# A change to a kernel

A Trainium2 kernel in raw Bass. Each change is traced through the code before it is run; then its result is given, and at the end why.

## The inputs

The reference program's inputs, by name, type and shape:

~~~text
x: float32 [16, 128, 256]
ctx_2048: float32 [16, 128, 256]
mask_BxSxS2_ff0: float32 [16, 128, 128]
g_xattn: float32 [4]
g_ffn: float32 [4]
L0_xattn_Wq: float32 [512, 256]
L0_xattn_Wk: float32 [256, 64]
L0_xattn_Wv: float32 [256, 64]
L0_xattn_Wsk: float32 [256, 64]
L0_xattn_Wsv: float32 [256, 64]
L0_xattn_Wo: float32 [256, 256]
L0_ffn_router_w: float32 [8, 256]
L0_ffn_w1: float32 [8, 256, 128]
L0_ffn_w2: float32 [8, 256, 128]
L0_ffn_w3: float32 [8, 128, 256]
L1_xattn_gamma: float32 []
L1_ffn_gate_w: float32 [8, 256]
L1_ffn_expert_w: float32 [8, 256, 256]
L1_ffn_expert_b: float32 [8, 256]
L2_xattn_wq: float32 [256, 256]
L2_xattn_bq: float32 [256]
L2_xattn_wk: float32 [256, 256]
L2_xattn_bk: float32 [256]
L2_xattn_wv: float32 [256, 256]
L2_xattn_bv: float32 [256]
L2_xattn_wo: float32 [256, 256]
L2_xattn_bo: float32 [256]
L2_ffn_factors: float32 [8, 256, 256]
L2_ffn_bias: float32 [256]
L3_ffn_w12: float32 [8, 256, 256]
L3_ffn_w3: float32 [8, 256, 128]
L3_ffn_router_w: float32 [8, 256]
L3_ffn_expert_bias: float32 [8]
L3_ffn_sw1: float32 [1024, 256]
L3_ffn_sw2: float32 [1024, 256]
L3_ffn_sw3: float32 [256, 1024]
~~~

## The kernel

This version passes the check below. Parts that the changes do not touch are left out, as marked.

~~~python
import numpy as np
from contextlib import ExitStack
import concourse.bass as bass
from concourse import mybir
F32 = mybir.dt.float32
BF16 = mybir.dt.bfloat16
F32R = mybir.dt.float32r
U32 = mybir.dt.uint32
ALU = mybir.AluOpType
ACT = mybir.ActivationFunctionType
AX = mybir.AxisListType
NB = 16
T = 128
C = 256
# ... lines 15 to 35 left out
    def __init__(self, sem, per, credit=0, base=0):
        self.sem, self.per, self.credit = sem, per, base + credit
        self.given = credit
    def at(self, item, k):
        return item * self.per + (k + self.credit)
def bass_program(nc, a, out, n_stages=8):
    ctx = ExitStack()
    with ctx:
        def sb(name, shape, dt=F32):
            return ctx.enter_context(nc.sbuf_tensor(name, shape, dt))
        def sem(name):
            return ctx.enter_context(nc.semaphore(name))
# ... lines 48 to 50 left out
        def bank(n, k=1):
            return psum[:, 512 * n:512 * (n + k)]
        x = sb("x", [128, NB, C])
        ident = sb("ident", [128, 128])
        identb = sb("identb", [128, 128], BF16)
        gates = sb("gates", [128, 9])
        loaded_x = [sem("loaded_x0"), sem("loaded_x1")]
        loaded_later = sem("loaded_later")
        loaded_c = sem("loaded_c")
        gates_ready = sem("gates_ready")
        x_done = Flag(sem("x_done"), 1)
        stats = sb("stats", [128, 4, 6])
        mv = sb("mv", [128, 4, 2])
        veps = sb("veps", [128, 4, 1])
        rstd = sb("rstd", [128, 4, 1])
        minus_half = sb("minus_half", [128, 1])
        xn = sb("xn", [128, 2, 2, C])
# ... lines 68 to 76 left out
        ext0 = sb("ext0", [128, 6144], BF16)
# ... lines 78 to 83 left out
        PT = sb("PT", [128, 12 * 512])
# ... lines 85 to 96 left out
        rden = sb("rden", [128, 512])
        bc_sb = sb("bc_sb", [128, 512])
# ... lines 99 to 124 left out
        dl = sb("dl", [128, 2, 1])
        th = sb("th", [128, 2, 8])
        wk = sb("wk", [128, 2, 2])
        den = sb("den", [128, 2, 1])
        oh = sb("oh", [128, 2, 2, TOP_E])
# ... lines 130 to 136 stand in the diff
        v_raw = sb("v_raw", [128, 2, 2 * 128])
# ... lines 138 to 145 stand in the diff
        gg = sb("gg", [128, 1])
        cnat = sb("cnat", [128, 2, C])
# ... lines 148 to 164 left out
        q_tmp = sb("q_tmp", [128, C])
# ... lines 166 to 181 left out
        def over(at, name, shape, dt=F32):
# ... lines 183 to 194 left out
        hTf = over(rden_at, "hTf", [128, 4, 2 * T])
        parts_at = here()
# ... lines 197 to 203 stand in the diff
        eb_split = Flag(sem("eb_split"), 5, 1)
        factors = PT[:, 2048:6144]
        fsum_ready = sem("fsum_ready")
        escr = nc.dram_tensor("escr", (3, TOP_E * C), BF16, kind="Internal").ap()
        kscr = nc.dram_tensor("kscr", (NB, 3, 128, C), BF16, kind="Internal").ap()
        qscr = nc.dram_tensor("qscr", (2, 3, 128, C), BF16, kind="Internal").ap()
# ... lines 210 to 215 left out
        def stage_flags(s, names, n_items=NB):
            for n, per, credit in names:
                count = NB // 2 if n[-1] in "01" else NB if (n, per, credit) in LN else n_items
                if (n, credit) not in shared:
                    shared[n, credit] = [sem(n + (f"_{credit}" if credit else "")), 0]
                entry = shared[n, credit]
                f[s, n] = Flag(entry[0], per, credit, entry[1])
                entry[1] += per * count
        given = set()
        def give(eng, keys):
            for key in keys:
                fl = f.get(key)
                if fl and fl.given and (key[1], fl.given) not in given:
                    given.add((key[1], fl.given))
                    eng.sem_inc(fl.sem, fl.given)
        LN = [("stats", 1, 0), ("mv", 1, 0), ("veps", 1, 0), ("rstd", 1, 0), ("xn", 1, 0)]
# ... lines 232 to 238 left out
        def ff_flags(s):
# ... lines 240 to 250 left out
            if s in (1, 7):
# ... lines 252 to 261 stand in the diff
                             ("mxT_psum", 1, 0), ("mxT", 1, 0), ("st", 1, 0), ("p", 2, 2), ("pv", 1, 0), ("pvc", 1, 0), ("pvT", 1, 0), ("rden", 1, 0), ("on", 1, 0),
                             ("oquant", 6, 0), ("oT_psum", 1, 0), ("oT", 1, 0), ("y", 1, 0), ("fin", 2, 0)])
        ff_flags(5)
        stage_flags(6, LN + [("w7_raw0", 16, 0), ("w7_raw1", 16, 0), ("w7_high", 1, 0), ("w7_low", 1, 0), ("ctx_loaded0", 16, 0), ("ctx_loaded1", 16, 0), ("rows_loaded0", 16, 0), ("rows_loaded1", 16, 0), ("s_psum", 1, 0), ("s", 1, 0), ("y", 1, 0)])
        ff_flags(7)
        ends[0] = (x_done.sem, NB)
# ... lines 268 to 270 left out
        for n, s in enumerate((2, 4, 6)):
            ends[s] = (x_done.sem, NB * (n + 2))
        block = ctx.enter_context(nc.Block())
        def plain(eng):
            eng.sem_inc(waited, 1)
# ... lines 276 to 286 left out
        def ln_stats(s, dve, b, slot, i4):
            F = lambda n: f[s, n]
            nc.vector.bn_stats(stats[:, i4], x[:, b]).then_inc(F("stats").sem, 1)
            dve.wait_ge(F("stats").sem, F("stats").at(b, 1))
            plain(dve)
            nc.vector.bn_aggr(mv[:, i4], stats[:, i4]).then_inc(F("mv").sem, 1)
        def ln_apply(s, dve, b, i4, out_):
            F = lambda n: f[s, n]
            dve.wait_ge(F("rstd").sem, F("rstd").at(b, 1))
            nc.vector.tensor_scalar(out_, x[:, b], mv[:, i4, 0:1], rstd[:, i4], ALU.subtract, ALU.mult).then_inc(F("xn").sem, 1)
        def rstd_step(st, pool):
            F = lambda n: f[st, n]
            def rs(b, s):
                pool.wait_ge(F("mv").sem, F("mv").at(b, 1))
                plain(pool)
                nc.gpsimd.tensor_scalar(veps[:, s], mv[:, s, 1:2], EPS_LN, None, ALU.add).then_inc(F("veps").sem, 1)
                pool.wait_ge(F("veps").sem, F("veps").at(b, 1))
                nc.gpsimd.tensor_tensor(rstd[:, s], veps[:, s], minus_half[:], ALU.pow).then_inc(F("rstd").sem, 1)
            return rs
        def pool_stage(st, pool):
            rs = rstd_step(st, pool)
# ... lines 308 to 311 left out
        def split3(V, eng, src, dst, res, fl, item, k0=0):
# ... lines 313 to 323 left out
        def pipeline(eng, first, body, last, ahead=1, n_items=NB):
            first()
            body(None, 0, ahead, 0, ahead // 2, 0)
            loops = (n_items - 1 - ahead) // 2
# ... lines 328 to 344 left out
        def s0_dve(dve):
            F = lambda n: f[0, n]
            V = nc.vector
            def wait(n, b, k):
                dve.wait_ge(F(n).sem, F(n).at(b, k))
# ... lines 350 to 365 left out
            def normalise(p):
                wait("pvT", p, 1)
                pv = bank(2).rearrange("p (m w) -> p m w", w=32)
                V.reciprocal(rden[:, 0:32].rearrange("p (m u) -> p m u", u=2), pv[:, :, 16:18]).then_inc(F("rden").sem, 1)
                wait("rden", p, 1)
                V.tensor_tensor(o_n[:].rearrange("p q h -> p (q h)").rearrange("p (m u d) -> p m u d", u=2, d=D0),
                                pv[:, :, 0:16].rearrange("p m (u d) -> p m u d", u=2),
                                rden[:, 0:32].rearrange("p (m u) -> p m u", u=2).unsqueeze(3).to_broadcast([128, 16, 2, D0]), ALU.mult).then_inc(F("on").sem, 1)
# ... lines 374 to 376 left out
            def maxima(b, k):
                fill = SCORE_FILLS[k]
                w, m, u0 = QUERY_WINDOWS[fill[0][0]][1], len(fill), 4 * fill[0][0] + fill[0][1]
                wait("sq", b, k + 1)
                src = bank(4, 2).rearrange("p (e c) -> p e c", e=2)[:, :, 0:m * w].rearrange("p e (j w) -> p e j w", w=w)
                V.tensor_reduce(mx0[:, u0:u0 + m].rearrange("p j e -> p e j"), src, axis=AX.X, op=ALU.max, negate=True).then_inc(F("mx").sem, 1)
# ... lines 383 to 386 left out
            def body(i, s, half_i):
                pp, b, n, m = i - 2, i, i + 1, i + 2
# ... lines 389 to 416 left out
                    V.tensor_copy(mxq0[:].rearrange("p b q -> p (b q)"), bank(4).bitcast(BF16)[:, 0:512]).then_inc(F("mxT").sem, 1)
# ... lines 418 to 421 left out
            def wait(n, b, k):
                act.wait_ge(F(n).sem, F(n).at(b, k))
# ... lines 424 to 462 left out
            def wait(n, b, k):
                pe.wait_ge(F(n).sem, F(n).at(b, k))
# ... lines 465 to 510 left out
                t.then_inc(F("sq").sem, 1)
# ... lines 512 to 528 left out
                t.then_inc(F("st").sem, 1)
# ... lines 530 to 596 left out
                    values(p, 1 - s, VALUE_TILES[2:6]).then_inc(F("pv").sem, 1)
# ... lines 598 to 604 left out
                    t.then_inc(F("mxT_psum").sem, 1)
# ... lines 606 to 612 left out
            def wait(n, b, k):
                pool.wait_ge(F(n).sem, F(n).at(b, k))
                plain(pool)
# ... lines 616 to 645 left out
            def body(i, s, half_i):
                b, n, m = i, i + 1, i + 2
                if among(m):
                    rs(m, s)
                if among(n):
                    k_split(n, 1 - s)
                if among(b):
                    place_values(b, s)
                    context(b, s, half_i)
# ... lines 655 to 659 left out
        def quant(dve, src, dst, sc, tmp, fl, item, k0, amax_done=False):
# ... lines 661 to 719 left out
                nc.vector.bn_aggr(mv[:, 2 * s + u], stats[:, 2 * s + u]).then_inc(F("mv").sem, 1)
# ... lines 721 to 725 left out
            pe.wait_ge(F("xn").sem, F("xn").at(2 * p + 1, 1))
# ... lines 727 to 852 left out
            def first():
                ff_front_pe(st, pe, 0, 0)
                router_pe(st, pe, 0, 0)
# ... lines 856 to 885 left out
            def first():
                if st == 1:
                    act.wait_ge(w_loaded[1], 16)
                    split_weights(0)
                    split_weights(1)
                ff_front_act(st, act, 0, 0)
                router_act(st, act, 0)
# ... lines 893 to 909 left out
        def glu_dve(st, dve):
# ... lines 911 to 925 left out
            def add(b, s, i):
                acc = F("acc")
                dve.wait_ge(F("y").sem, F("y").at(b, i + 1))
                if i > 0:
                    dve.wait_ge(acc.sem, acc.at(b, i))
                for u in range(2):
                    t = V.scalar_tensor_tensor(x[:, 2 * b + u], bank(4 + i % 2)[:, C * u:C * (u + 1)], cw[:, s, u, i:i + 1], x[:, 2 * b + u], ALU.mult, ALU.add)
                t.then_inc(acc.sem, 1)
            def first():
                ff_front_dve(st, dve, 0, 0)
                if st == 1:
                    split_weights(0)
                low_x(st, dve, 0, 0)
                if st == 1:
                    split_weights(1)
                for k in range(ROUTE_STEPS[st]):
                    router_step(st, dve, 0, 0, k)
# ... lines 943 to 984 left out
        def s3_pe(pe):
            F = lambda n: f[3, n]
            MM = nc.tensor.matmul
            def first():
                ff_front_pe(3, pe, 0, 0)
                router_pe(3, pe, 0, 0)
# ... lines 991 to 1012 left out
        def s3_act(act):
# ... lines 1014 to 1016 left out
            def first():
                for j in range(4):
                    if j == 1:
                        front(0, 0)
                    nc.scalar.copy(w3h[:, :, 512 * j:512 * (j + 1)], w3e[:, :, 512 * j:512 * (j + 1)]).then_inc(w3_high, 1)
            pipeline(act, first, lambda p, b, n, s, turn, turn_b: front(n, 1 - s) if n is not None else None, lambda p, s: None, n_items=NB // 2)
        def s3_dve(dve):
# ... lines 1024 to 1028 left out
            def first():
                ff_front_dve(3, dve, 0, 0)
                split_weights(0)
                low_x(3, dve, 0, 0)
                for k in range(ROUTE_STEPS[3]):
                    router_step(3, dve, 0, 0, k)
                for j in range(1, 4):
                    split_weights(j)
            def body(p, b, n, s, turn, turn_b):
# ... lines 1038 to 1041 left out
                for j in range(4):
                    dve.wait_ge(F("y").sem, F("y").at(b, j + 1))
                    for e in range(2):
                        for u in range(2):
# ... lines 1046 to 1048 left out
                            nc.vector.scalar_tensor_tensor(x[:, 2 * b + u], bank(2 + 2 * (j % 2) + u)[:, C * e:C * (e + 1)], cw[:, s, u, 2 * j + e:2 * j + e + 1],
                                                           x[:, 2 * b + u], ALU.mult, ALU.add).then_inc(acc.sem, 1)
# ... lines 1051 to 1061 left out
            def body(p, b, n, s, turn, turn_b):
                pe.wait_ge(F("xnT").sem, F("xnT").at(b, 1))
                if n is not None:
                    ff_front_pe(5, pe, n, 1 - s)
                pe.wait_ge(F("acc").sem, F("acc").at(b, -1))
                for u in range(2):
                    for c in range(NC):
                        t = nc.tensor.matmul(bank(2 + s)[:, C * u:C * (u + 1)], xnT[:, s, c, T * u:T * (u + 1)], fsum[:, c], start=(c == 0), stop=(c == NC - 1))
                t.then_inc(F("y").sem, 1)
# ... lines 1071 to 1075 left out
        def s5_dve(dve):
            F = lambda n: f[5, n]
            V = nc.vector
            def first():
                ff_front_dve(5, dve, 0, 0)
                ff_front_dve(5, dve, 1, 1)
            def body(p, b, n, s, turn, turn_b):
                xs = x[:, bass.ds(2 * b, 2)]
                V.tensor_tensor(xs, xs, fb[:].unsqueeze(1).to_broadcast([128, 2, C]), ALU.add).then_inc(F("bias").sem, 1)
# ... lines 1085 to 1087 left out
                dve.wait_ge(F("bias").sem, F("bias").at(b, 1))
                dve.wait_ge(F("y").sem, F("y").at(b, 1))
# ... lines 1090 to 1137 stand in the diff
            P.memset(tail[:, 0:816], 0.0).then_inc(v2_ready, 1)
# ... lines 1139 to 1264 stand in the diff
                sp.dma_start(ctxT[:, s], a["ctxT"][:, b]).then_inc(F(f"ctx_loaded{s}").sem, 16)
                sp.dma_start(msk[:, s, 0], a["mask"][:, b]).then_inc(F(f"msk_loaded{s}").sem, 16)
# ... lines 1267 to 1269 left out
            with sp.Fori(0, NB // 2 - 1) as i:
# ... lines 1271 to 1275 left out
        def s4_pool(pool):
            F = lambda n: f[4, n]
            P = nc.gpsimd
            rs = rstd_step(4, pool)
            def split(b, s, turn, wait=True):
                pool.wait_ge(F(f"msk_loaded{s}").sem, F(f"msk_loaded{s}").at(turn, 32))
                plain(pool)
                if wait:
                    pool.wait_ge(F("st").sem, F("st").at(b, -1))
                    plain(pool)
                P.tensor_copy(mskp[:, s, :, 0], msk[:, s]).then_inc(F("msk").sem, 1)
                pool.wait_ge(F("msk").sem, F("msk").at(b, 1))
                P.tensor_tensor(mskp[:, s, :, 1], msk[:, s], mskp[:, s, :, 0].bitcast(F32), ALU.subtract).then_inc(F("msk").sem, 1)
# ... lines 1289 to 1296 left out
        def s4_dve(dve):
            F = lambda n: f[4, n]
            V = nc.vector
            def wait(n, b, k):
                dve.wait_ge(F(n).sem, F(n).at(b, k))
            def quantise(b, s):
                wait("xn", b, 1)
                quant(dve, xn[:, s, 0], qx[:], qsc[:, s], qt_f[:], F("quant"), b, 0)
            def scale(b, s):
# ... lines 1306 to 1315 left out
            def finish(p):
                wait("pvT", p, 1)
                pv = bank(3).rearrange("p (h w) -> p h w", w=32)
                V.reciprocal(rden[:, 0:16].unsqueeze(2), pv[:, :, 16:17]).then_inc(F("rden").sem, 1)
# ... lines 1320 to 1322 left out
                                rden[:, 0:16].rearrange("p (r g) -> p r g", r=4).unsqueeze(3).to_broadcast([128, 4, 4, 16]), ALU.mult).then_inc(F("on").sem, 1)
# ... lines 1324 to 1335 left out
            def first():
                ln_stats(4, dve, 0, None, 0)
                ln_apply(4, dve, 0, 0, xn[:, 0, 0])
                quantise(0, 0)
                scale(0, 0)
# ... lines 1341 to 1345 left out
                    V.tensor_reduce(mx4[:, 8 * k:8 * k + 8], bank(4 + 2 * k, 2).rearrange("p (h l) -> p h l", h=8), axis=AX.X, op=ALU.max, negate=True).then_inc(F("mx").sem, 1)
# ... lines 1347 to 1351 left out
                V.tensor_copy(mxq4[0:48, :], bank(2).bitcast(BF16)[0:48, 0:128]).then_inc(F("mxT").sem, 1)
# ... lines 1353 to 1364 left out
        def s4_act(act):
            F = lambda n: f[4, n]
            A = nc.scalar
            def wait(n, b, k):
                act.wait_ge(F(n).sem, F(n).at(b, k))
# ... lines 1370 to 1382 left out
            def first():
                copy_x(0)
                copy_k(0, 0)
                copy_q(0, 0)
# ... lines 1387 to 1404 left out
        def s4_pe(pe):
            F = lambda n: f[4, n]
            MM = nc.tensor.matmul
            def wait(n, b, k):
                pe.wait_ge(F(n).sem, F(n).at(b, k))
# ... lines 1410 to 1445 left out
                t.then_inc(F("pv").sem, 1)
# ... lines 1447 to 1462 left out
            def first():
                transpose_x(0)
                project(0, 0, 0)
                transpose_q(0)
# ... lines 1467 to 1476 left out
                t.then_inc(F("sq").sem, 1)
# ... lines 1478 to 1484 left out
                nc.tensor.transpose(bank(2).bitcast(BF16)[0:48, 0:128], mxp4[:].rearrange("p r h -> p (r h)"), identb[:]).then_inc(F("mxT_psum").sem, 1)
# ... lines 1486 to 1494 left out
                t.then_inc(F("st").sem, 1)
# ... lines 1496 to 1533 left out
        def s6_dve(dve):
# ... lines 1535 to 1538 left out
            def first():
                norm(0, 0)
                norm(1, 1)
            def body(p, b, n, s, turn, turn_b):
                if n is not None:
                    dve.wait_ge(F("s_psum").sem, F("s_psum").at(b, 1))
                    norm(n, s)
                dve.wait_ge(F("w7_high").sem, F("w7_high").at(b, 1))
                nc.vector.tensor_tensor(w7l[:, bass.ds(b * W7C, W7C)], w7_raw[:, s], w7h[:, bass.ds(b * W7C, W7C)].bitcast(F32), ALU.subtract).then_inc(F("w7_low").sem, 1)
                dve.wait_ge(F("y").sem, F("y").at(b, 1))
                nc.vector.scalar_tensor_tensor(x[:, b], bank(4 + s)[:, 0:C], gates[:, 3:4], x[:, b], ALU.mult, ALU.add).then_inc(x_done.sem, 1)
# ... lines 1550 to 1559 left out
        def s6_pe(pe):
            F = lambda n: f[6, n]
            MM = nc.tensor.matmul
            def scores(b, s, turn):
                pe.wait_ge(F("xn").sem, F("xn").at(b, 1))
                pe.wait_ge(F(f"rows_loaded{s}").sem, F(f"rows_loaded{s}").at(turn, 16))
                for n in range(2):
                    t = MM(bank(2 + s)[:, C * n:C * (n + 1)], xn[:, s, 0, 128 * n:128 * (n + 1)], cnat[:, s], start=True, stop=True)
                t.then_inc(F("s_psum").sem, 1)
            def body(p, b, n, s, turn, turn_b):
                if n is not None:
                    scores(n, 1 - s, turn)
                pe.wait_ge(F(f"ctx_loaded{s}").sem, F(f"ctx_loaded{s}").at(turn_b, 16))
                pe.wait_ge(F("s").sem, F("s").at(b, 1))
                pe.wait_ge(x_done.sem, b + (3 * NB - 1))
# ... lines 1575 to 1581 left out
        def ctx_split(pool, fetch):
            def one(b, u, turn):
                first = isinstance(b, int) and b < 2
                last = isinstance(b, int) and b >= NB - 2
                pool.wait_ge(c_in[u], turn * 16 + 16)
                plain(pool)
                if not first:
                    pool.wait_ge(c_out[u], turn * 16)
                split3(nc.gpsimd, pool, cnat[:, u], lambda n: cparts[:, u, n], cres[:], c_parts, b)
                pool.wait_ge(c_parts.sem, c_parts.at(b, 4))
                pool.dma_start(kscr[b].rearrange("r p n -> p r n"), cparts[:, u]).then_inc(c_out[u], 16)
# ... lines 1593 to 1596 left out
        def _(sp):
# ... lines 1598 to 1602 left out
            sp.dma_start(ext0[:, 0:2400], a["ext0"].bitcast(BF16)).then_inc(loaded_s0, 16)
            sp.dma_start(w0o, a["w0o"]).then_inc(loaded_s0, 16)
            sp.dma_start(x[:, 2:NB], a["x"][:, 2:NB]).then_inc(loaded_x[1], 16)
            sp.dma_start(arena[:, 0:10240], a["w13"]).then_inc(w_loaded[1], 16)
# ... lines 1607 to 1613 stand in the diff
                sp.dma_start(wq_n, a["w4n"].rearrange("p (w o c) -> p w o c", w=2, o=2)).then_inc(w_loaded[4], 16)
            if n_stages > 2:
# ... lines 1616 to 1619 left out
            if n_stages > 3:
# ... lines 1621 to 1629 left out
            for q in range(4):
                if n_stages == 8:
                    sp.wait_ge(f[7, "acc"].sem, f[7, "acc"].at(2 * q + 2, 0))
                else:
                    sp.wait_ge(*ends[n_stages - 1])
# ... lines 1635 to 1637 left out
        def _(act):
# ... lines 1639 to 1645 left out
            A.activation(gates[:, 0:8], gates[:, 0:8], ACT.Tanh).then_inc(gates_ready, 1)
            for s in range(2):
                A.copy(q_parts[:, s, :, 48:64], q_const[:].rearrange("p (h r) -> p h r", h=H0))
                A.copy(k_parts[:, s, :, :, 48:64], k_const[:].rearrange("p (c h r) -> p c h r", c=2, h=HK0)).then_inc(gates_ready, 1)
            give(act, [(2, "p")])
            s0_act(act)
            for s, prog in enumerate((None, lambda: glu_act(1, act), lambda: s2_act(act), lambda: s3_act(act), lambda: s4_act(act),
                                      lambda: s5_act(act), lambda: s6_act(act), lambda: glu_act(7, act))):
                if 0 < s < n_stages:
                    stage_over(act, s)
                    if s == 1:
                        act.wait_ge(loaded_later, LOADS_1)
                    prog()
        @block.vector
        def _(dve):
            V = nc.vector
            V.memset(minus_half[:], -0.5)
            V.memset(v0[:, 0], 0.0)
# ... lines 1664 to 1670 stand in the diff
            dve.wait_ge(zero_ready, 2)
# ... lines 1672 to 1674 left out
            give(dve, [(s, n) for s in (1, 3, 5, 7) for n in ("h", "acc", "lg")])
# ... lines 1676 to 1683 left out
            V.tensor_tensor(gg[:], gates[:, 1:2], gates[:, 8:9], ALU.mult).then_inc(G.sem, 1)
            dve.wait_ge(G.sem, 1)
            s0_dve(dve)
            if n_stages > 1:
                stage_over(dve, 1)
                dve.wait_ge(loaded_later, LOADS_1)
# ... lines 1690 to 1705 left out
            if n_stages > 5:
                stage_over(dve, 5)
                V.tensor_scalar(fb[:], fb[:], gates[:, 6:7], None, ALU.mult).then_inc(G.sem, 1)
# ... lines 1709 to 1717 left out
        def _(pool):
            P = nc.gpsimd
# ... lines 1720 to 1737 left out
            for s in range(1, n_stages):
# ... lines 1739 to 1741 left out
                elif s == 4:
# ... lines 1743 to 1745 left out
                    P.tensor_copy(fsum, fv[:, 0]).then_inc(fsum_ready, 1)
                    for k in range(1, 8):
                        pool.wait_ge(fsum_ready, k)
                        P.tensor_tensor(fsum, fsum, fv[:, k], ALU.add).then_inc(fsum_ready, 1)
# ... lines 1750 to 1756 left out
        def _(pe):
# ... lines 1758 to 1761 left out
            for s, prog in enumerate((None, lambda: glu_pe(1, pe), lambda: (s4_weights_pe(pe) if n_stages > 4 else None, s2_pe(pe)), lambda: s3_pe(pe), lambda: s4_pe(pe),
                                      lambda: s5_pe(pe), lambda: s6_pe(pe), lambda: glu_pe(7, pe))):
                if 0 < s < n_stages:
                    stage_over(pe, s)
                    if s in (1, 3):
                        pe.wait_ge(w_loaded[1], 16)
                        pe.wait_ge(loaded_later, LOADS_1)
# ... lines 1769 to 1774 left out
                    if s == 7:
# ... lines 1776 to 1782 stand in the diff
        return ((u + 0x7FFF + ((u >> 16) & 1)) >> 16).astype(np.uint16)
    def back(bits):
        return (bits.astype(np.uint32) << 16).view(np.float32)
    def chunks(w):
        return np.ascontiguousarray(w.reshape(NC, 128, -1).transpose(1, 0, 2))
    d = {}
    d["x"] = np.ascontiguousarray(inp["x"].transpose(1, 0, 2))
    d["ctxT"] = np.ascontiguousarray(inp["ctx_2048"].reshape(NB, T, NC, 128).transpose(3, 0, 2, 1))
# ... lines 1791 to 1834 left out
    s1, s2 = (inp[n].reshape(8, 128, C).transpose(0, 2, 1) for n in ("L3_ffn_sw1", "L3_ffn_sw2"))
    down = np.concatenate([inp["L3_ffn_w3"].transpose(0, 2, 1), inp["L3_ffn_sw3"].T.reshape(8, 128, C)])
    d["w7"] = np.ascontiguousarray(np.concatenate(units(np.concatenate([w12[:, :, :128], s1]), np.concatenate([w12[:, :, 128:], s2]), down), 1))
    d["wr"] = np.ascontiguousarray(np.stack([chunks(inp[n].T) for n in ("L0_ffn_router_w", "L1_ffn_gate_w", "L3_ffn_router_w")], 1))
    d["iota8"] = np.ascontiguousarray(np.broadcast_to(np.arange(8, dtype=np.float32), (128, 8)))
    d["sbias"] = np.ascontiguousarray(np.broadcast_to(inp["L3_ffn_expert_bias"], (128, 8)))
# ... lines 1841 to 1849 stand in the diff
    d["bkc"] = np.ascontiguousarray(inp["L2_xattn_bk"].reshape(2, 2, 4, 16).transpose(0, 2, 1, 3).reshape(2, 128).T)
    d["wvT"] = chunks(inp["L2_xattn_wv"].T)
    d["rows4"] = np.ascontiguousarray(np.broadcast_to(np.stack([inp["L2_xattn_bq"], inp["L2_xattn_bv"], inp["L2_xattn_bo"]]), (128, 3, C)))
    d["w4n"] = np.ascontiguousarray(np.stack([inp[n].reshape(2, 128, C).transpose(1, 0, 2) for n in ("L2_xattn_wq", "L2_xattn_wo")], 1).reshape(128, -1))
    d["mask"] = np.ascontiguousarray(inp["mask_BxSxS2_ff0"].transpose(1, 0, 2))
    d["maskT"] = np.ascontiguousarray(inp["mask_BxSxS2_ff0"].transpose(2, 0, 1))
    sel = np.zeros((96, 16, 128), np.float32)
# ... lines 1857 to 1876 left out
~~~

## The check

Each version is built for the chip and then run in the instruction-level simulator with its race detector on. The run must end, and the outputs must be finite and agree with the reference within bounds. A version can fail by a data race, a semaphore race, a deadlock, NaN or inf, wrong values, a read of memory that it has not written, or a refusal by the build. The simulator fills memory that was never written with NaN and refuses most reads of bytes that still belong to an earlier tile. The race detector takes semaphore waits and drains, with what follows from them, as order. Queue order serves between TensorE's matmuls and transposes, except in the row-tile case below; on another engine it does not order a compute instruction's write after an earlier compute instruction's read, whatever the distance. It also counts as data races, when nothing orders them, two engines on one PSUM bank and 32-partition quadrant, reads included; two matmuls from different row tiles of one tiling mode into one bank and quadrant; and two Pool instructions in which different Q7 cores both read or both write the same 16 partitions, the cores being counted from each operand's start partition. A wait on an engine's compute instruction covers its earlier compute instructions. Most reads of SBUF or PSUM bytes last written under another tensor's name are refused, padding included.

## Change 1, to the kernel above

~~~diff
--- before.py
+++ after.py
@@ -130,7 +130,7 @@
         ohs = sb("ohs", [128, 2, 2, TOP_E])
         cw = sb("cw", [128, 2, 2, TOP_E])
         sil = sb("sil", [128, 2, 2 * T])
-        qop = ext0[0:96, 0:4096].rearrange("p (s h n) -> p s h n", s=2, h=8)
+        qop = ext0[0:120, 0:6144].rearrange("p (s h n) -> p s h n", s=3, h=8)
         xparts_at = here()
         xparts = sb("xparts", [128, 2, 3, C], BF16)
         xres = sb("xres", [128, C])
@@ -138,8 +138,6 @@
         v2 = tail[:, 0:768].rearrange("p (s l m w) -> p s l m w", s=2, l=2, m=4)
         ones2 = tail[:, 768:816]
         v2_ready = sem("v2_ready")
-        sel2 = sb("sel2", [96, 8, 128], BF16)
-        mxq2 = sb("mxq2", [96, C], BF16)
         mx2 = sb("mx2", [128, 2, 8])
         mxr2 = sb("mxr2", [128, 2, 8])
         mxp2 = sb("mxp2", [128, 2, 3, 8], BF16)
@@ -197,7 +195,8 @@
         W7C = W7 // NB
         w7_raw = over(parts_at, "w7_raw", [128, 2, W7C])
         with nc.sbuf_tensor("q_parts", [128, 2, H0, R0], BF16) as q_parts:
-            kop = q_parts[:].rearrange("p s h r -> p (s h r)")[0:96].rearrange("p (s h n) -> p s h n", s=2, h=8)
+            kop01 = q_parts[:].rearrange("p s h r -> p (s h r)")[0:120].rearrange("p (s h n) -> p s h n", s=2, h=8)
+        kop = [kop01[:, 0], kop01[:, 1], PT[0:120, 4096:5120].bitcast(BF16).rearrange("p (h n) -> p h n", h=8)]
         mskp = sb("mskp", [128, 2, 2, 2, T], F32R)
         ident_r = sb("ident_r", [128, 128], F32R)
         eb_in, eb_out, eb_loaded = sem("eb_in"), sem("eb_out"), sem("eb_loaded")
@@ -252,10 +251,11 @@
                 names += [("up", n, 0), ("silu", n, 0), ("h", n, 2)]
             stage_flags(s, names, NB // 2)
         ff_flags(1)
-        stage_flags(2, LN + [("parts", 5, 0), ("q_stored0", 16, 0), ("q_stored1", 16, 0), ("q_loaded0", 96, 0), ("q_loaded1", 96, 0),
-                             ("k_loaded0", 96, 0), ("k_loaded1", 96, 0), ("v_loaded0", 16, 0), ("v_loaded1", 16, 0), ("v", 1, 0),
-                             ("sq", 4, 0), ("mx", 4, 0), ("mparts", 4, 0), ("mxT_psum", 1, 0), ("mxT", 1, 0), ("st", 4, 0), ("p", 4, 2),
+        stage_flags(2, LN + [("parts", 4, 0), ("q_stored0", 16, 0), ("q_stored1", 16, 0), ("v_loaded0", 16, 0), ("v_loaded1", 16, 0), ("v", 1, 0),
+                             ("sq", 4, 0), ("mx", 4, 0), ("mparts", 4, 0), ("mxT_psum", 1, 0), ("mxT", 2, 0), ("st", 4, 0), ("p", 4, 0),
                              ("pv", 1, 0), ("rden", 1, 0), ("on", 1, 0)])
+        sel2_in = sem("sel2_in")
+        k_in2, q_in2 = ([sem(f"{n}_in2_{u}") for u in range(3)] for n in "kq")
         ff_flags(3)
         stage_flags(4, LN + [("ctx_loaded0", 16, 0), ("ctx_loaded1", 16, 0), ("msk_loaded0", 32, 0), ("msk_loaded1", 32, 0), ("msk", 2, 0), ("quant", 6, 0), ("xT_psum", 1, 0), ("xT", 1, 0), ("q_psum", 1, 0), ("k_psum", 1, 0),
                              ("qdve", 3, 0), ("k", 2, 0), ("qT_psum", 1, 0), ("qT", 1, 0), ("sq", 1, 0), ("mx", 2, 0), ("mparts", 4, 0),
@@ -1090,48 +1090,67 @@
                 V.scalar_tensor_tensor(xs, bank(2 + s).rearrange("p (u c) -> p u c", u=2), gs5[:], xs, ALU.mult, ALU.add).then_inc(F("acc").sem, 1)
             pipeline(dve, first, body, lambda p, s: None, ahead=2, n_items=NB // 2)
         POS_Q, POS_K = (0, 1, 0, 1, 0, 2), (0, 0, 1, 1, 2, 0)
+        def s2_turns(body):
+            for i in range(-3, NB + 2):
+                body(i, i % 2)
+        def inside(b):
+            return 0 <= b < NB
         def s2_sp(sp):
             F = lambda n: f[2, n]
-            def load_k(b, s):
+            def wait(n, b, k):
+                sp.wait_ge(F(n).sem, F(n).at(b, k))
+            def load_k(n):
                 for r in range(6):
-                    sp.dma_start(kop[16 * r:16 * (r + 1), s], kscr[b, POS_K[r]].rearrange("(h d) n -> d h n", d=16)).then_inc(F(f"k_loaded{s}").sem, 16)
-            def load_v(b, s):
-                sp.dma_start(v_raw[:, s], a["ctxT16"][:, b]).then_inc(F(f"v_loaded{s}").sem, 16)
-            def store_q(b, s, turn):
-                sp.wait_ge(F("parts").sem, F("parts").at(b, 5))
-                sp.dma_start(qscr[s].rearrange("r p n -> p r n"), xparts[:, s]).then_inc(F(f"q_stored{s}").sem, 16)
-            def load_q(b, s, turn):
-                sp.wait_ge(F(f"q_stored{s}").sem, F(f"q_stored{s}").at(turn, 16))
-                for r in range(6):
-                    sp.dma_start(qop[16 * r:16 * (r + 1), s], qscr[s, POS_Q[r]].rearrange("(h d) n -> d h n", d=16)).then_inc(F(f"q_loaded{s}").sem, 16)
+                    sp.dma_start(kop[n % 3][16 * r:16 * (r + 1)], kscr[n, POS_K[r]].rearrange("(h d) n -> d h n", d=16)).then_inc(k_in2[n % 3], 16)
+            def load_v(n):
+                sp.dma_start(v_raw[:, n % 2], a["ctxT16"][:, n]).then_inc(F(f"v_loaded{n % 2}").sem, 16)
+            for k in range(3):
+                sp.dma_start(kop[k][96:120].rearrange("p h n -> p (h n)"), a["sel2"].bitcast(BF16)).then_inc(sel2_in, 16)
             for u in range(2):
                 sp.wait_ge(c_out[u], 16 * (NB // 2))
-            for b in range(2):
-                load_k(b, b)
-                load_v(b, b)
+            for n in range(2):
+                load_k(n)
+                load_v(n)
             stage_over(sp, 2)
-            for b in range(2):
-                store_q(b, b, 0)
-                load_q(b, b, 0)
-            with sp.Fori(0, NB // 2 - 1) as i:
-                for u in range(2):
-                    b, n = i * 2 + u, i * 2 + (u + 2)
-                    store_q(n, u, i + 1)
-                    sp.wait_ge(F("st").sem, F("st").at(b, 4))
-                    load_k(n, u)
-                    load_q(n, u, i + 1)
-                    sp.wait_ge(F("v").sem, F("v").at(b, 1))
-                    load_v(n, u)
+            load_k(2)
+            def body(i, s):
+                n, sn = i + 3, 1 - s
+                if not inside(n):
+                    return
+                wait("parts", n, 4)
+                sp.dma_start(qscr[sn].rearrange("r p n -> p r n"), xparts[:, sn]).then_inc(F(f"q_stored{sn}").sem, 16)
+                if i >= 0:
+                    wait("st", i, 4)
+                    load_k(n)
+                wait(f"q_stored{sn}", n // 2, 16)
+                for r in range(6):
+                    sp.dma_start(qop[16 * r:16 * (r + 1), n % 3], qscr[sn, POS_Q[r]].rearrange("(h d) n -> d h n", d=16)).then_inc(q_in2[n % 3], 16)
+                if n >= 2:
+                    wait("v", n - 2, 1)
+                    load_v(n)
+            s2_turns(body)
         def s2_pool(pool):
             F = lambda n: f[2, n]
             P = nc.gpsimd
             rs = rstd_step(2, pool)
-            def lay(b, s, turn, wait=True):
-                pool.wait_ge(F(f"v_loaded{s}").sem, F(f"v_loaded{s}").at(turn, 16))
+            def wait(n, b, k):
+                pool.wait_ge(F(n).sem, F(n).at(b, k))
                 plain(pool)
-                if wait:
-                    pool.wait_ge(F("pv").sem, F("pv").at(b, -1))
-                    plain(pool)
+            def normalise(n, s):
+                wait("rstd", n, 1)
+                P.tensor_scalar(xn[:, s, 0], x[:, n], mv[:, s, 0:1], rstd[:, s], ALU.subtract, ALU.mult).then_inc(F("xn").sem, 1)
+            def operands(n, s):
+                wait("xn", n, 1)
+                if n >= 2:
+                    wait(f"q_stored{s}", n // 2 - 1, 16)
+                split3(P, pool, xn[:, s, 0], lambda r: xparts[:, s, r], xres[:], F("parts"), n)
+            def add(p):
+                wait("on", p, 1)
+                P.tensor_tensor(x[:, p], x[:, p], q_tmp[:], ALU.add).then_inc(x_done.sem, 1)
+            def lay(b, s):
+                wait(f"v_loaded{s}", b // 2, 16)
+                if b >= 2:
+                    wait("pv", b - 2, 1)
                 raw = v_raw[:, s].rearrange("p (l m e d) -> p l m e d", l=2, e=2, d=16)
                 P.tensor_copy(v2[:, s, :, :, 0:16], raw[:, :, :, 0])
                 P.tensor_copy(v2[:, s, :, :, 32:48], raw[:, :, :, 1]).then_inc(F("v").sem, 1)
@@ -1139,126 +1158,141 @@
             pool.wait_ge(v2_ready, 1)
             P.memset(ones2[:, 0:16], 1.0)
             P.memset(ones2[:, 32:48], 1.0).then_inc(v2_ready, 1)
-            rs(0, 0)
-            rs(1, 1)
-            lay(0, 0, 0, False)
-            rs(2, 0)
-            lay(1, 1, 0, False)
-            loops = (NB - 4) // 2
-            with pool.Fori(0, loops) as i:
-                for u in range(2):
-                    rs(i * 2 + (u + 3), (u + 1) % 2)
-                    lay(i * 2 + (u + 2), u, i + 1)
-            b = NB - 3
-            rs(b + 2, (b + 2) % 2)
-            lay(b + 1, (b + 1) % 2, (b + 1) // 2)
-            lay(b + 2, (b + 2) % 2, (b + 2) // 2)
+            def body(i, s):
+                pp, b, n = i - 2, i, i + 3
+                if inside(n):
+                    rs(n, 1 - s)
+                    normalise(n, 1 - s)
+                if inside(pp):
+                    add(pp)
+                if inside(n):
+                    operands(n, 1 - s)
+                if inside(b):
+                    lay(b, s)
+            s2_turns(body)
         def s2_dve(dve):
             F = lambda n: f[2, n]
             V = nc.vector
             def wait(n, b, k):
                 dve.wait_ge(F(n).sem, F(n).at(b, k))
-            def operands(b, s):
-                ln_apply(2, dve, b, s, xn[:, s, 0])
-                P = F("parts")
-                wait("xn", b, 1)
-                split3(V, dve, xn[:, s, 0], lambda n: xparts[:, s, n], xres[:], P, b)
-                V.tensor_copy(dl[:, 0, 0:1], dl[:, 0, 0:1]).then_inc(P.sem, 1)
-            def finish(p):
+            def reciprocals(p, s):
                 wait("pv", p, 1)
-                V.reciprocal(bc_sb[:, 0:C], bank(3)[:, C:2 * C]).then_inc(F("rden").sem, 1)
+                V.reciprocal(bc_sb[:, 0:C], bank(2 + s)[:, C:2 * C]).then_inc(F("rden").sem, 1)
+            def scale(p, s):
                 wait("rden", p, 1)
-                V.scalar_tensor_tensor(q_tmp[:], bank(3)[:, 0:C], gg[:], bc_sb[:, 0:C], ALU.mult, ALU.mult).then_inc(F("on").sem, 1)
-                wait("on", p, 1)
-                V.tensor_tensor(x[:, p], x[:, p], q_tmp[:], ALU.add).then_inc(x_done.sem, 1)
-            def first():
-                for b in range(2):
-                    ln_stats(2, dve, b, None, b)
-                for b in range(2):
-                    operands(b, b)
-                if n_stages > 4:
+                if p > 0:
+                    dve.wait_ge(x_done.sem, NB + p)
+                V.scalar_tensor_tensor(q_tmp[:], bank(2 + s)[:, 0:C], gg[:], bc_sb[:, 0:C], ALU.mult, ALU.mult).then_inc(F("on").sem, 1)
+            def maxima(b, k):
+                wait("sq", b, k + 1)
+                V.tensor_reduce(mx2[:, k // 2, 4 * (k % 2):4 * (k % 2) + 4], bank(4 - 4 * (k % 2), 2).rearrange("p (h l) -> p h l", h=4),
+                                axis=AX.X, op=ALU.max, negate=True).then_inc(F("mx").sem, 1)
+            def body(i, s):
+                pp, b, n = i - 2, i, i + 3
+                if inside(b):
+                    maxima(b, 0)
+                    maxima(b, 1)
+                if inside(n):
+                    ln_stats(2, dve, n, None, 1 - s)
+                if inside(pp):
+                    reciprocals(pp, s)
+                if inside(b):
+                    maxima(b, 2)
+                if inside(pp):
+                    scale(pp, s)
+                if i == -1 and n_stages > 4:
                     s4_weights_dve(dve)
-            def body(p, b, n, s, turn, turn_b):
-                if n is not None:
-                    ln_stats(2, dve, n, None, s)
-                for k in range(4):
-                    wait("sq", b, k + 1)
-                    V.tensor_reduce(mx2[:, k // 2, 4 * (k % 2):4 * (k % 2) + 4], bank(4 + 2 * (k % 2), 2).rearrange("p (h l) -> p h l", h=4),
-                                    axis=AX.X, op=ALU.max, negate=True).then_inc(F("mx").sem, 1)
-                wait("mx", b, 4)
-                split3(V, dve, mx2[:], lambda n: mxp2[:, :, n], mxr2[:], F("mparts"), b)
-                wait("mxT_psum", b, 1)
-                V.tensor_copy(mxq2[0:24, :], bank(1).bitcast(BF16)[0:24, 0:256]).then_inc(F("mxT").sem, 1)
-                if p is not None:
-                    finish(p)
-                if n is not None:
-                    operands(n, s)
-            pipeline(dve, first, body, lambda p, s: finish(p), ahead=2)
+                if inside(b):
+                    maxima(b, 3)
+                    wait("mx", b, 4)
+                    split3(V, dve, mx2[:], lambda n: mxp2[:, :, n], mxr2[:], F("mparts"), b)
+            s2_turns(body)
         def s2_act(act):
             F = lambda n: f[2, n]
-            def body(p, b, n, s, turn, turn_b):
-                for k in range(4):
-                    act.wait_ge(F("st").sem, F("st").at(b, k + 1))
-                    nc.scalar.activation(PT[:, 1024 * k:1024 * (k + 1)], bank(4 + 2 * (k % 2), 2), ACT.Exp, scale=0.25).then_inc(F("p").sem, 1)
-            pipeline(act, lambda: None, body, lambda p, s: None, ahead=2)
+            def body(i, s):
+                p, b = i - 1, i
+                if inside(p):
+                    for k in range(4):
+                        act.wait_ge(F("st").sem, F("st").at(p, k + 1))
+                        nc.scalar.activation(PT[:, 1024 * k:1024 * (k + 1)], bank(6, 2), ACT.Exp, scale=0.25).then_inc(F("p").sem, 1)
+                if inside(b):
+                    act.wait_ge(F("mxT_psum").sem, F("mxT_psum").at(b, 1))
+                    src = bank(2 + s).bitcast(BF16)[0:24, 0:256].unsqueeze(1).to_broadcast([24, 4, C])
+                    for e in range(2):
+                        nc.scalar.copy(qop[96:120, b % 3].rearrange("p (m e) n -> p m e n", e=2)[:, :, e], src).then_inc(F("mxT").sem, 1)
+            s2_turns(body)
         def s2_pe(pe):
             F = lambda n: f[2, n]
             MM = nc.tensor.matmul
             def wait(n, b, k):
                 pe.wait_ge(F(n).sem, F(n).at(b, k))
-            def values(b, s, parts):
-                ptv = PT[:, 0:4096].rearrange("p (m e l q) -> p m e l q", m=4, e=2, l=2)
-                wait("v", b, 1)
-                wait("p", b, 4)
-                if parts[0] == 0:
-                    pe.wait_ge(x_done.sem, b + NB)
+            def scores(b, k):
+                if k < 2:
+                    if b > 0:
+                        wait("mx", b - 1, k + 3)
+                else:
+                    wait("mx", b, k - 1)
+                if k == 0:
+                    pe.wait_ge(q_in2[b % 3], b // 3 * 96 + 96)
+                    pe.wait_ge(k_in2[b % 3], b // 3 * 96 + 96)
+                qt, h0 = k // 2, 4 * (k % 2)
+                for h in range(4):
+                    t = MM(bank(4 - 4 * (k % 2), 2)[:, 256 * h:256 * (h + 1)], qop[0:96, b % 3, h0 + h, 128 * qt:128 * (qt + 1)], kop[b % 3][0:96, h0 + h], start=True, stop=True)
+                t.then_inc(F("sq").sem, 1)
+            def key_scores(p, k):
+                wait("mxT", p, 1 + k // 2)
+                if p > 0 or k > 0:
+                    wait("p", p, k)
+                e, lt = k // 2, k % 2
+                for m in range(4):
+                    h = 2 * m + e
+                    t = MM(bank(6, 2)[:, 256 * m:256 * (m + 1)], kop[p % 3][:, h, 128 * lt:128 * (lt + 1)], qop[:, p % 3, h], start=True, stop=True)
+                t.then_inc(F("st").sem, 1)
+            def values(p, s, k):
+                e, lt = k // 2, k % 2
+                if k == 0:
+                    wait("v", p, 1)
+                    wait("mxT", p, 2)
+                    if p >= 2:
+                        wait("on", p - 2, 1)
+                wait("p", p, k + 1)
+                for what in range(2):
+                    for m in range(4):
+                        g = (v2[:, s, lt, m] if what == 0 else ones2)[:, 16 * e:16 * e + 32]
+                        t = MM(bank(2 + s)[32 * m:32 * (m + 1), C * what:C * (what + 1)], g, PT[:, 1024 * k + 256 * m:1024 * k + 256 * (m + 1)],
+                               start=(k == 0 and what == 0), stop=(k == 3), skip_group_check=True)
+                return t
+            pe.wait_ge(v2_ready, 2)
+            pe.wait_ge(sel2_in, 48)
+            def body(i, s):
+                p, b, n = i - 1, i, i + 1
+                if inside(p):
+                    key_scores(p, 0)
+                if inside(b):
+                    scores(b, 2)
+                if inside(p):
+                    key_scores(p, 1)
+                    values(p, 1 - s, 0)
+                if inside(b):
+                    scores(b, 3)
+                if inside(p):
+                    key_scores(p, 2)
+                    values(p, 1 - s, 1)
+                    key_scores(p, 3)
+                    values(p, 1 - s, 2)
+                if inside(n):
+                    scores(n, 0)
+                if inside(b):
+                    wait("mparts", b, 4)
                     plain(pe)
-                for k in parts:
-                    e, lt = k // 2, k % 2
-                    for what in range(2):
-                        for m in range(4):
-                            g = (v2[:, s, lt, m] if what == 0 else ones2)[:, 16 * e:16 * e + 32]
-                            t = MM(bank(3)[32 * m:32 * (m + 1), C * what:C * (what + 1)], g, ptv[:, m, e, lt],
-                                   start=(k == 0 and what == 0), stop=(k == 3), skip_group_check=True)
-                if parts[-1] == 3:
-                    t.then_inc(F("pv").sem, 1)
-            def body(p, b, n, s, turn, turn_b):
-                wait(f"q_loaded{s}", turn_b, 96)
-                wait(f"k_loaded{s}", turn_b, 96)
-                for k in range(4):
-                    if k < 2:
-                        wait("p", b, k - 1)
-                    else:
-                        wait("mx", b, k - 1)
-                    qt, h0 = k // 2, 4 * (k % 2)
-                    for h in range(4):
-                        t = MM(bank(4 + 2 * (k % 2), 2)[:, 256 * h:256 * (h + 1)], qop[:, s, h0 + h, 128 * qt:128 * (qt + 1)], kop[:, s, h0 + h], start=True, stop=True)
-                    t.then_inc(F("sq").sem, 1)
-                    if p is not None and k == 1:
-                        values(p, 1 - s, range(0, 2))
-                if p is not None:
-                    values(p, 1 - s, range(2, 3))
-                wait("mparts", b, 4)
-                plain(pe)
-                for qt in range(2):
-                    t = nc.tensor.transpose(bank(1).bitcast(BF16)[0:24, 128 * qt:128 * (qt + 1)], mxp2[:, qt].rearrange("p r h -> p (r h)"), identb[:])
-                t.then_inc(F("mxT_psum").sem, 1)
-                if p is not None:
-                    values(p, 1 - s, range(3, 4))
-                wait("mxT", b, 1)
-                for k in range(4):
-                    if k < 2:
-                        wait("mx", b, 3 + k)
-                    else:
-                        wait("p", b, k - 1)
-                    for j in range(2):
-                        h = 2 * k + j
-                        for lt in range(2):
-                            o = bank(4 + 2 * (k % 2) + j)[:, 256 * lt:256 * (lt + 1)]
-                            MM(o, sel2[:, h], mxq2[:], start=True, stop=False)
-                            t = MM(o, kop[:, s, h, 128 * lt:128 * (lt + 1)], qop[:, s, h], start=False, stop=True)
-                    t.then_inc(F("st").sem, 1)
-            pipeline(pe, lambda: pe.wait_ge(v2_ready, 2), body, lambda p, s: values(p, s, range(4)), ahead=2)
+                    for qt in range(2):
+                        t = nc.tensor.transpose(bank(2 + s).bitcast(BF16)[0:24, 128 * qt:128 * (qt + 1)], mxp2[:, qt].rearrange("p r h -> p (r h)"), identb[:])
+                    t.then_inc(F("mxT_psum").sem, 1)
+                if inside(p):
+                    values(p, 1 - s, 3).then_inc(F("pv").sem, 1)
+                if inside(n):
+                    scores(n, 1)
+            s2_turns(body)
         def s4_sp(sp):
             F = lambda n: f[4, n]
             def load(b, s):
@@ -1607,7 +1641,6 @@
             for t, name in ((wr, "wr"), (iota8, "iota8"), (sbias, "sbias"), (bkc, "bkc"), (fb, "fb")):
                 sp.dma_start(t[:], a[name]).then_inc(loaded_later, 16)
             sp.dma_start(rows4[:, 0:3], a["rows4"]).then_inc(loaded_later, 16)
-            sp.dma_start(sel2[:], a["sel2"].bitcast(BF16)).then_inc(loaded_later, 16)
             s0_sp(sp)
             if n_stages > 1:
                 stage_over(sp, 1)
@@ -1664,7 +1697,6 @@
             V.memset(qpad[:], 0.0)
             V.memset(onesf[:], 1.0)
             V.memset(ones96[:], 1.0)
-            V.memset(mxq2[:], 0.0)
             V.memset(mxq4[:], 0.0)
             V.memset(dl[:], 0.0)
             V.memset(th[:], 0.0).then_inc(zero_ready, 1)
@@ -1776,7 +1808,7 @@
                         pe.wait_ge(f[6, "w7_low"].sem, NB)
                     prog()
 LOADS_0 = 16 * (2 + 2 + 4)
-LOADS_1 = 16 * 7
+LOADS_1 = 16 * 6
 def layouts(inp):
     def bf16(v):
         u = np.ascontiguousarray(v, np.float32).view(np.uint32).astype(np.uint64)
@@ -1841,9 +1873,7 @@
     d["eb"] = np.ascontiguousarray(inp["L1_ffn_expert_b"].reshape(128, 16))
     d["ctx"] = np.ascontiguousarray(inp["ctx_2048"].transpose(1, 0, 2))
     d["ctxT16"] = np.ascontiguousarray(inp["ctx_2048"].reshape(NB, 8, 16, 2, 128).transpose(4, 0, 3, 1, 2).reshape(128, NB, 256))
-    sel = np.zeros((96, 8, 128), np.float32)
-    for h in range(8):
-        sel[h:24:8, h] = 1.0
+    sel = np.broadcast_to(np.tile(np.eye(8, dtype=np.float32), (3, 1))[:, :, None], (24, 8, C)).reshape(24, -1)
     d["sel2"] = bf16(sel)
     wk = inp["L2_xattn_wk"].T.reshape(C, 2, 2, 4, 16).transpose(0, 1, 3, 2, 4)
     d["wkT"] = np.ascontiguousarray(chunks(wk.reshape(C, -1)).reshape(128, NC, 2, 128))
~~~

### Trace

1. The diff in order.
 - `qop`: [0:120, 0:6144] of `ext0`, three slots of 8x256 bf16.
 - `sel2`, `mxq2` removed from SBUF.
 - `kop`: two slots over `q_parts`, rows 0:120; a third in `PT[0:120, 4096:5120]`.
 - Flags: `parts` 5 to 4, `mxT` 1 to 2, `p` credit 2 to 0; `q_loaded`/`k_loaded` replaced by `k_in2`, `q_in2`, `sel2_in`.
 - `s2_sp`, `s2_pool`, `s2_dve`, `s2_act`, `s2_pe` rewritten as unrolled turns i = -3..17.
 - `sel2` load and `mxq2` memset removed; `LOADS_1` 7 to 6; host `sel2` becomes [24, 2048].

2. Shapes. One slot is 8x256 = 2048 bf16; three make 6144, the width of `ext0`. `PT` columns 4096:5120 fp32 are 2048 bf16. `PT` has 6144 columns, and the `p` tiles use 0:4096. Rows 96:120 hold 24 rows: (r, h) for q and the selector for k. Host `sel2`: row 8r+h', column (h, n), is 1 where h' = h, so the 120-row product adds the three parts of the negated maximum of head h. Matmul `kop[:, h, 128lt..].T @ qop[:, h]` gives [key, query] plus the maximum of query n. Correct.

3. Loads count. `LOADS_1` drops by 16 with one DMA removed from `loaded_later`: consistent. `sel2_in` gets three DMAs, 48, waited as 48.

4. Partition starts. The ACT copy reads `bank(2+s)` partitions 0:24 and writes `qop[96:120]`: 24 partitions from 96, inside one quadrant. Source: 256 bf16 broadcast over 4 m; destination view [24, 4, 256] with e fixed. Shapes agree. K=120 matmul starts at partition 0.

5. Does `kop[2]` overlap stage-1 use? `factors = PT[:, 2048:6144]`, a view used elsewhere, and the definitions of `fsum` and `fv` lie in left-out lines. SP writes `kop[2][96:120]` before `stage_over(sp, 2)`, along with `kop[0]`, `kop[1]`, while `load_k(2)` comes after it. Question: who uses `PT[96:120, 4096:5120]` before stage 2? Stage 0 probabilities use `PT`; `PT` has 12*512 columns, so stage 0 plausibly reaches column 6144. SP issues the sel2 loads after whatever precedes `s2_sp`; its call is in left-out lines after `stage_over(sp, 1)`, which orders the end of stage 0. Stage 1 is `glu`; the `fsum` accumulation appears in the pool block under `elif s == 4`, and `factors` is loaded in unseen lines. The order deciding this is not printed.

6. `q_parts` rows 96:120 were s0 buffers; `c_out` waits came only before `load_k` on the old path, but `stage_over(sp, 1)` again precedes. The ACT writes q rows 96:120 in `qop`, part of `ext0`, whose first 2400 columns were loaded for stage 0; stage 2 on ACT follows `stage_over(act, 2)`. Closed.

7. SP turns. i=-3: n=0, sn = 1-(-3%2) = 1-1 = 0. Right parity. `wait("parts", 0, 4)`, store to `qscr[0]`, wait `q_stored0` 16, six loads to `qop` slot 0. i=-2: n=1, sn=1. i=-1: n=2, sn=0: `parts` 2, store qscr[0] again while the earlier loads of item 0 from `qscr[0]` may be in flight. Question: what orders the read of `qscr[0]` by the six loads of n=0 before the write by the store of n=2? The loads increment `q_in2[0]`; SP does not wait on it. `wait("parts", 2, 4)` comes from Pool; `operands(2)` waits `xn` and `q_stored0` turn 0, not the loads. `xn` at 2 waits `rstd`, which follows `mv`, from DVE `ln_stats(2, ...)` at i=-1.

8. Following DVE: at i=-1, `inside(b)` is false, so `ln_stats(2)` runs without any `sq` wait. `normalise(2)` rewrites `xn[:, 0, 0]`, needing only `rstd`. So no chain contains `q_in2[0]` reaching 96. PE waits on it at `scores(0, 0)`, at i=-1 of PE, but nothing in the n=2 path depends on `sq` of item 0: DVE `maxima(0, 0)` is at i=0, after the i=-1 `ln_stats`. Pool `add` starts at i=2. Thus this DVE and Pool chain does not order the store for n=2 after the loads for n=0.

9. Does issue order serve? Loads from `qscr[0]` read DRAM; the later store writes it. The DMA page of the Trainium skill says nothing orders DMAs across the 16 engines and that the author's order is the completion semaphore. The loads split [16, 8, 256] with k=16, and the store's source has 128 partitions, also 16 engines, but which engine reads which bytes differs. So issue order alone does not settle the DRAM write-after-read. Same question at n=3, i=0: SP there waits `parts` of 3. `ln_stats(3)` on DVE at i=0 follows `maxima(0, 0)`, which waits `sq` of 0, hence PE passed `q_in2[0]`. But the buffer needed is `qscr[1]`, read by item 1's loads, signalled by `q_in2[1]`, which PE waits for at `scores(1, 0)`, in PE turn i=0 after `scores(0, 3)`.

10. DVE turn 0 reaches `ln_stats(3)` after only `maxima(0, 1)`; so item 1's loads are not in this chain either. Middle: n=8, i=5: store on `qscr[0]`; reads by item 6's loads; `q_in2[0]` for 6 awaited at `scores(6, 0)` in PE turn 5. DVE turn 5: `maxima(5, 0)`, `maxima(5, 1)`, then `ln_stats(8)`. `maxima(5, 1)` waits `sq` of item 5 k=1, `scores(5, 1)` at the end of PE turn 4. So `scores(6, 0)` is not in the chain. The same holds each turn up to n=15. In the passing code, `store_q(n, u)` for n = b+2 had `parts` of n made by `operands` after `mxT_psum` of b, which followed `q_loaded` for b: ordered.

11. Other places. `kop` slot reload at n=3 waits `st(0, 4)`, the last key score of item 0: ordered, and that also covers `qop` rows. ACT writes `qop[96:120, b%3]` after `mxT_psum(b)`; key scores of b-3 are earlier on PE: ordered. Banks 0-1, 4-5 for scores, 6-7 for keys, 2/3 for values and transposes. Transpose of b into `bank(2+s)` before `on(b-2)`: PE `values(p,1-s,0)` waits `on(p-2)` with p=b-1, that is b-3; the transpose of b writes bank 2+s, still read by `scale(b-2)`. `maxima(b, 3)` and `mparts` follow `scale(b-2)` on DVE in turn b, and the transpose waits `mparts(b)`, whose wait covers earlier DVE instructions. Ordered.

12. ACT reads `bank(2+s)` and `values(b, k=0)` waits `mxT(b, 2)`: ordered. `xparts` slot reuse waits `q_stored`; `xn` slot reuse follows `parts(n-2)` on Pool, waited inside `split3` in lines left out. PE `key_scores(p, 0)` waits `p(p, 0)`, all prior exps: ordered. `ext0` and `sel2` concerns rest on unseen lines.

13. Forecast: the riskiest place is the store to `qscr[sn]` at n ≥ 2 while the six loads of n-2 may still read it. No printed wait names their completion before the store, so the detector should report a DRAM data race, first at n=2. No deadlock appears in the turns: SP's `st(i, 4)` and `v(n-2)` are met by PE and Pool work on items already loaded.

Verdict before the run: it fails with a data race (chance of passing: 13 in 100).

### Result

The version failed with a data race.

~~~text
RaceCondition: Single-core race (core 0)
WRITE(mv) without proper synchronization with prior op READ(mv) which is Pool instruction #500, but this WRITE is only synchronized with Pool instructions through #496.
Prior Instruction I-6373 :  PL TensorScalarPtr out=[dt.float32@veps_set:[[4, 128], [1, 1]]] in=[dt.float32@mv_set+1:[[8, 128], [1, 1]], 0.00001] op0=AluOpType.add reverse0=False op1=AluOpType.bypass reverse1=False apply_transpose=False is_tensor_scalar_addr=False is_scalar_tensor_tensor=False is_tensor_tensor_scan=False negate_second_output=False  update:S[veps]++1
Current Instruction I-3038 : DVE BNStatsAggregate out=[dt.float32@mv_set:[[8, 128], [1, 2]]] in=[dt.float32@stats_set:[[24, 128], [1, 6]]]  update:S[mv]++1
~~~

## Trying a fix

DVE `bn_aggr` overwrites `mv` slot 0 while Pool #500, the `veps` step, may still read it; DVE knows Pool only through #496. Three memsets precede Pool's first `veps`, so #500 is likely item 0's and the write item 2's. The change moved `xn` to Pool and dropped DVE's `rstd` wait. A repair needs item n-2's `xn` before `ln_stats`: this covers both Pool reads. Three related places are changed as well. Steps 8 to 10 name the `qscr` reuse; it gets a `q_in2` wait. `reciprocals(15)` rewrites `bc_sb` without a wait on `scale(14)`, because turn 16 has no maxima. Stage 2's `p` credit became 0, so `give(act, [(2, "p")])` gives nothing, although stage 4 still counts 2; key 4 supplies it, and `given` prevents a double grant.

~~~diff
--- before.py
+++ after.py
@@ -1119,4 +1119,6 @@
                     return
                 wait("parts", n, 4)
+                if n >= 2:
+                    sp.wait_ge(q_in2[(n - 2) % 3], (n - 2) // 3 * 96 + 96)
                 sp.dma_start(qscr[sn].rearrange("r p n -> p r n"), xparts[:, sn]).then_inc(F(f"q_stored{sn}").sem, 16)
                 if i >= 0:
@@ -1177,4 +1179,6 @@
                 dve.wait_ge(F(n).sem, F(n).at(b, k))
             def reciprocals(p, s):
+                if p > 0:
+                    wait("on", p - 1, 1)
                 wait("pv", p, 1)
                 V.reciprocal(bc_sb[:, 0:C], bank(2 + s)[:, C:2 * C]).then_inc(F("rden").sem, 1)
@@ -1194,4 +1198,7 @@
                     maxima(b, 1)
                 if inside(n):
+                    if n >= 2:
+                        wait("xn", n - 2, 1)
+                        plain(dve)
                     ln_stats(2, dve, n, None, 1 - s)
                 if inside(pp):
@@ -1681,5 +1688,5 @@
                 A.copy(q_parts[:, s, :, 48:64], q_const[:].rearrange("p (h r) -> p h r", h=H0))
                 A.copy(k_parts[:, s, :, :, 48:64], k_const[:].rearrange("p (c h r) -> p c h r", c=2, h=HK0)).then_inc(gates_ready, 1)
-            give(act, [(2, "p")])
+            give(act, [(4, "p")])
             s0_act(act)
             for s, prog in enumerate((None, lambda: glu_act(1, act), lambda: s2_act(act), lambda: s3_act(act), lambda: s4_act(act),
~~~

Each buffer now has a completion wait before reuse: `mv` by `xn`, `qscr` by `q_in2`, `bc_sb` by `on`. The awaited work belongs to earlier items, so the waits close no cycle, and later increments follow the waits or the counted increments. The `p` credit returns for stage 4. The remaining risk is hidden faults in unprinted code: `s4_weights_pe` banks against early `scores(0, 1)`, and the `PT` selector rows loaded during stage 1. Chance of passing: 62 in 100.

The patched version passed the check.

The run confirms that the patched version passes; it was not run on a chip. The new `xn` wait cures the fault on `mv`. It holds DVE's `ln_stats` for item n until Pool has normalised item n-2, and the `q_in2` wait holds SP's store until item n-2's loads have landed. The `on` and `give` hunks were not tested alone and are not proven.

## Why change 1 failed

When two engines touch the same bytes and at least one of them writes, semaphore waits must order the two accesses, directly or through a chain. That is the check's rule, and the Trainium skill's architecture overview calls the engines independent processors. Before the change, DVE's `ln_apply` waited for `rstd`, and with it for Pool's earlier `veps` read, and DVE read `mv` itself. The change gave that second read to Pool as well and left `ln_stats` for item 2 without any wait that covers Pool's reads for item 0. A chip could be harmed: DVE could overwrite the statistics before Pool reads them.

The trace in hindsight. The forecast of a data race was right, but by another cause: steps 7 to 10 and 13 rest on `qscr`. Step 8 was near with "`ln_stats(2)` runs without any `sq` wait", yet it followed `xn` and never asked who still reads `mv`.

Step 13 is false in "the detector should report a DRAM data race, first at n=2": the report is on `mv`. The patched version adds the `q_in2` wait.

The trace also missed two places, neither run alone: `reciprocals(15)` had no wait covering `scale(14)`'s read of `bc_sb`, and `give(act, [(2, "p")])` gave nothing at credit 0, so stage 4's `p` likely lacked its 2. Steps 5 and 12 leaned on left-out lines.

To carry over. When a change moves a consumer such as `ln_apply` from one engine to another, list the waits that left the first engine with it, then check each slot that engine still rewrites, here `mv`, for a wait, direct or through a chain, that covers its remaining readers.
